# A change to a kernel

A Trainium2 kernel in raw Bass. Each change is traced through the code before it is run; then its result is given, and at the end why.

## The inputs

From the reference program:

~~~python
kernel_name = 'mk_decoder_preln_d1_seqx_r4_b5a06d'
~~~

The reference program's inputs, by name, type and shape:

~~~text
x: float32 [8, 256, 512]
ctx_1024: float32 [8, 256, 256]
fside_BxSx2_0: float32 [8, 256, 2]
L0_attn_wqkv: float32 [1536, 512]
L0_attn_wg: float32 [512, 512]
L0_attn_wo: float32 [512, 512]
L0_attn_gn_weight: float32 [8]
L0_attn_gn_bias: float32 [8]
L0_xattn_Wq: float32 [512, 512]
L0_xattn_Wkv: float32 [256, 1024]
L0_xattn_Wout: float32 [512, 512]
L0_xattn_bout: float32 [512]
L0_ffn_gate_w: float32 [8, 512]
L0_ffn_expert_fc1: float32 [8, 352, 512]
L0_ffn_expert_fc2: float32 [8, 352, 512]
L0_ffn_expert_proj: float32 [8, 512, 352]
L0_ffn_shared_fc1: float32 [1408, 512]
L0_ffn_shared_fc2: float32 [1408, 512]
L0_ffn_shared_proj: float32 [512, 1408]
L0_ffn_shared_gate_w: float32 [1, 512]
~~~

## The kernel

This version passes the check below. Parts that the changes do not touch are left out, as marked.

~~~python
from contextlib import ExitStack
import concourse.bass as bass
import numpy as np
from concourse import mybir
FP32 = mybir.dt.float32
FP32R = mybir.dt.float32r
FP16 = mybir.dt.float16
BF16 = mybir.dt.bfloat16
I32 = mybir.dt.int32
ALU = mybir.AluOpType
ACT = mybir.ActivationFunctionType
AX = mybir.AxisListType
P = 128
B, S, C = 8, 256, 512
NT = B * S // P
# ... lines 16 to 18 left out
RH, RD, ROT = 8, 64, 32
XH, XD, CTXW = 32, 16, 256
CKT = CTXW // P
E, FE, FS = 8, 352, 1408
SLOTS = (2 * NT * P + E - 1 + E * (P - 1)) // P
def as_f32(ap):
    return ap.bitcast(FP32)
def matmul3(nc, out, left, right, start, stop):
    (lh, ll), (rh, rl) = left, right
    nc.tensor.matmul(out, ll, rh, start=start, stop=False)
    nc.tensor.matmul(out, lh, rl, start=False, stop=False)
    return nc.tensor.matmul(out, lh, rh, start=False, stop=stop)
# ... lines 31 to 37 left out
class First:
    def __init__(self, nc):
        def sb(stack, name, shape, dt=FP32):
            return stack.enter_context(nc.sbuf_tensor("a_first_" + name, shape, dt))
        with ExitStack() as view:
            self.xh, self.xl = (sb(view, k, [P, KT, S], FP32R) for k in ("xh", "xl"))
            self.ch, self.cl = (sb(view, k, [P, CKT, S], FP32R) for k in ("ch", "cl"))
            self.craw = sb(view, "craw", [P, CKT, S])
            ac, hi, bs = sb(view, "ac", [P, 2, 2, S]), sb(view, "hi", [P, 2, 2, S], FP32R), sb(view, "bs", [P, 2, 2, S])
        with ExitStack() as view:
            sb(view, "under_lo", [P, 2 * KT * S + 3 * CKT * S + 2 * 4 * S])
# ... lines 49 to 62 stand in the diff
    held = []
    with ExitStack() as mem:
        def sb(name, shape, dt=FP32):
            return mem.enter_context(nc.sbuf_tensor("a_" + name, shape, dt))
        def sem(name):
            held.append(nc.alloc_semaphore("a_" + name))
            return held[-1]
        raw = table
        with nc.sbuf_tensor("a_q_hi", [P, 2, 2, S], FP32R) as q_hi:
            pass
        qT, kT = sb("qT", [P, KT, S]), sb("kT", [P, KT, S])
        wh, wl = [slots[k] for k in (0, 3, 6, 8, 2)], [slots[k] for k in (1, 4, 7, 9, 5)]
        qwh, kvh, qwl, kvl = (slots[k] for k in (0, 1, 3, 4))
# ... lines 76 to 80 left out
        first.xn = xn
# ... lines 82 to 87 left out
        with nc.sbuf_tensor("a_csr", [P, 2, NT, P], FP32) as csr:
# ... lines 89 to 92 left out
        with ExitStack() as view:
            view.enter_context(nc.sbuf_tensor("a_q_under_lo", [P, 4, 2, S], FP32))
# ... lines 95 to 112 left out
        def pb(name, shape):
            return mem.enter_context(nc.psum_tensor("a_" + name, shape, FP32))
        tp = pb("tp", [P, KT, S])
        gemm = pb("gemm", [P, 2, C])
        sc = pb("sc", [P, 2, 512])
        rt = pb("rt", [P, KT, S])
# ... lines 119 to 134 left out
        gemm_done, gemm_act = sem("gemm_done"), sem("gemm_act")
# ... lines 136 to 141 left out
        y_done, z_done, zh_done, zl_done = sem("y_done"), sem("z_done"), sem("zh_done"), sem("zl_done")
# ... lines 143 to 149 left out
        def _(sp):
# ... lines 151 to 174 left out
            for which in range(2):
                for g in range(B):
                    sp.dma_start(pack_dram[g, which, 3 * XD:3 * XD + 2, :, :, :].rearrange("r h c (a s) -> (r h c a) s", a=TB),
                                 fix[:, which, :]).then_inc(fix_out, 16)
# ... lines 179 to 184 left out
            sp.wait_ge(gemm_done, 8 * B)
            sp.dma_start(first.craw[:, :, :], ctx_dram[0, :, :, :]).then_inc(ctx0_in, 16)
            sp.wait_ge(cl0_done, 1)
            sp.dma_start(first.craw[:, :, :], ctx_dram[1, :, :, :]).then_inc(first.ctx_in, 16)
            for n in range(4):
                which, c = n // 2, n % 2
                landed = out0[max(n - 1, 0)]
                for split, done, terms in ((hi0, rh0_done, ((0, 2), (0, 1))[which]), (lo0, rl0_done, ((1,), (2,))[which])):
                    sp.wait_ge(done, n + 1)
                    for x in terms:
                        sp.dma_start(pack_dram[0, which, x * XD:(x + 1) * XD, :, c, :].rearrange("(r i) h s -> (i h) r s", r=2),
                                     as_f32(split[which][:, :, c, :])).then_inc(landed, 16)
                if n == 2:
                    sp.wait_ge(fix_out, 32 * B)
# ... lines 199 to 206 stand in the diff
            def transpose_x(b, first):
                pe.wait_ge(xn_done, b + 1)
                if not first:
                    pe.wait_ge(k_done, b)
                for t in range(TB):
                    for k in range(KT):
                        last = nc.tensor.transpose(tp[:, k, t * P:(t + 1) * P], xn[:, t, k * P:(k + 1) * P], ident[:, :])
                last.then_inc(tx_done, 1)
            def gemm_chunk(b, c, first, ks=range(KT)):
                if 0 in ks and (not first or c >= 2):
                    if first:
# ... lines 218 to 224 left out
                bank = gemm[:, c % 2, :]
# ... lines 226 to 228 left out
                if c >= 6:
# ... lines 230 to 234 left out
                    last.then_inc(gemm_done, 1)
# ... lines 236 to 258 left out
            def ret(b, p):
                pe.wait_ge(sd_done, b * 4 + p + 2)
                if p == 0:
                    pe.wait_ge(y_done, b + 1)
                for j, at, cols in ((0, slice(0, S), slice(0, S)), (1, slice(P, S), slice(S, 384))):
                    for e in range(2):
                        h = 2 * p + e
                        last = nc.tensor.matmul(rt[e * RD:(e + 1) * RD, p, at], vraw[:, j, h * RD:(h + 1) * RD],
                                                sd[:, p % 2, e, cols], start=j == 0, stop=j == 1)
                last.then_inc(ret_done, 1)
            def transpose_q(b):
# ... lines 270 to 272 left out
                for t in range(TB):
                    for k in range(KT):
                        last = nc.tensor.transpose(tp[:, k, t * P:(t + 1) * P], qk[:, 0, t, k * P:(k + 1) * P], ident[:, :])
                last.then_inc(tq_done, 1)
            def transpose_k(b):
                pe.wait_ge(rot_added, b * 4 + 4)
                pe.wait_ge(gemm_act, b * 8 + 4)
                pe.wait_ge(q_done, b + 1)
                for t in range(TB):
# ... lines 282 to 287 stand in the diff
                    pe.wait_ge(zl_done, b * 2 + 2 + half)
                    for t in range(TB):
                        if half == 0:
                            pe.wait_ge(kq_read, 3 + t)
                        for k in range(2 * half, 2 * half + 2):
                            last = matmul3(nc, gemm[:, t, :], (zh[:, k, t * P:(t + 1) * P], zl[:, k, t * P:(t + 1) * P]),
# ... lines 294 to 337 left out
            def body(b, lead):
                if lead:
                    output(b - 1)
                for p in range(KT):
                    if p == 0:
                        pe.wait_ge(xl_done, b + 2)
                    gemm_chunk(b + 1, p, False, (0, 1))
                    if p + 1 < KT:
                        scores(b, p + 1)
                    gemm_chunk(b + 1, p, False, (2, 3))
                    ret(b, p)
                gemm_chunk(b + 1, 4, False)
                transpose_q(b + 1)
                gemm_chunk(b + 1, 5, False, (0, 1))
                pe.wait_ge(gst_done, b + 1)
                nc.tensor.matmul(sc[:, 0, 0:2 * KT], blk[:, :], gm[:, :, :], start=True, stop=True).then_inc(gmm_done, 1)
                gemm_chunk(b + 1, 5, False, (2, 3))
                transpose_k(b + 1)
                gemm_chunk(b + 1, 6, False)
                transpose_x(b + 2, False)
                gemm_chunk(b + 1, 7, False)
                scores(b + 1, 0)
            def last_body(b):
# ... lines 361 to 372 left out
                nc.tensor.matmul(sc[:, 0, 0:2 * KT], blk[:, :], gm[:, :, :], start=True, stop=True).then_inc(gmm_done, 1)
                first_q(0)
                turn_table(4)
                turn_table(5)
# ... lines 377 to 390 stand in the diff
            first_turn(0).then_inc(tile_tx, 1)
            run_in(4)
            pe.wait_ge(xn_done, 1)
            first_turn(1).then_inc(tx_done, 1)
            run_in(12)
            pe.wait_ge(tile_xl, 1)
            for c in range(8):
# ... lines 398 to 400 left out
                if c == 4:
                    transpose_q(0)
                if c == 5:
                    transpose_k(0)
# ... lines 405 to 410 stand in the diff
            with pe.Fori(1, B - 2) as b:
                body(b, True)
            body(B - 2, True)
            last_body(B - 1)
        @block.vector
        def _(dve):
            def tile_at(b, t):
                return X[:, t, :] if isinstance(b, int) and b == B else X[:, b * TB + t, :]
# ... lines 419 to 435 left out
            def x_low(b, high=xh, low=xl):
                dve.wait_ge(xh_done, b + 1)
                nc.vector.tensor_tensor(low[:, :, :], tp[:, :, :], as_f32(high[:, :, :]), ALU.subtract).then_inc(xl_done, 1)
            def first_take(which, n):
                dve.wait_ge(kq_mm, 2 * which + n + 1)
# ... lines 441 to 443 left out
                src = gemm[:, n, :].rearrange("p (r s) -> p r s", s=S)
# ... lines 445 to 448 left out
            def rotate(c, gb, first=False):
# ... lines 450 to 452 left out
                t, which = c % 2, c // 2
                src = gemm[:, c % 2, :].rearrange("p (h d) -> p h d", h=RH)
# ... lines 455 to 528 left out
            def body(b, lead, base):
                own = Chain(dve, dve_own, 0 if isinstance(b, int) else OWN, b, base)
                x_low(b + 1)
                decayed(b, 0)
                cap_gate(b)
                if lead:
                    add_output(b - 1)
                decayed(b, 1)
                numerators(b)
                rotate(0, b + 1)
                decayed(b, 2)
                dve.wait_ge(d_done, b + 1)
                reciprocals((0, 1))
                rotate(1, b + 1)
                if not lead:
                    dve.wait_ge(x_in[2], 16)
                statistics(own, b + 2)
                decayed(b, 3)
                reciprocals((2, 3))
                group_stats(b, 1, 0)
                group_stats(b, 1, 1)
                rotate(2, b + 1)
                reciprocals((4, 5))
                own.step(reciprocals((6, 7)))
                rotate(3, b + 1)
                group_stats(b, 3, 2)
                own.step(group_stats(b, 3, 3))
                group_sums(own)
                gate_products(own)
                variances(own, b)
                coefficients(own, b)
                normalize(b + 2)
                dve.wait_ge(y_done, b + 2)
                dve.wait_ge(mish_done, b + 1)
                nc.vector.tensor_tensor(z[:, :, :], y[:, :, :], mish[:, :, :], ALU.mult)\
                    .then_inc(z_done, 1)
                if isinstance(b, int) and b == B - 2:
                    next_low_half(0)
                    next_low_half(1)
                return base + own.n
# ... lines 569 to 632 left out
            def first_low_x(t, high, done):
                dve.wait_ge(high, 1)
                at = slice(t * P, (t + 1) * P)
# ... lines 636 to 685 left out
        def _(act):
            def chunk_out(c, gb):
                act.wait_ge(gemm_done, gb * 8 + c + 1)
                bank = gemm[:, c % 2, :]
                if c < 4:
                    src = bank.rearrange("p (h d) -> p h d", h=RH)[:, :, ROT:RD]
                    dst = qk[:, c // 2, c % 2, :].rearrange("p (h d) -> p h d", h=RH)[:, :, ROT:RD]
                    nc.scalar.copy(dst, src).then_inc(gemm_act, 1)
                elif c < 6:
                    nc.scalar.copy(vraw[:, c - 4, :], bank).then_inc(gemm_act, 1)
                else:
                    g = 2 * (c - 6)
                    nc.scalar.copy(graw[:, g:g + 2, :].rearrange("p m s -> p (m s)"), bank).then_inc(gemm_act, 1)
            def q_out(b):
                act.wait_ge(tq_done, b + 1)
                nc.scalar.copy(qT[:, :, :], tp[:, :, :]).then_inc(q_done, 1)
            def k_out(b):
                act.wait_ge(tk_done, b + 1)
                nc.scalar.copy(kT[:, :, :], tp[:, :, :]).then_inc(k_done, 1)
            def next_high(n):
                act.wait_ge(next_in[n], 16)
                nc.scalar.copy(slots[1 - n], raw[:, n, :]).then_inc(next_done, 1)
            def normed(b):
                act.wait_ge(coef_done, b + 1)
                for m in range(KT):
                    last = nc.scalar.activation(y[:, m, :], rt[:, m, :], ACT.Identity, bias=gb[:, m:m + 1], scale=ga[:, m:m + 1])
                last.then_inc(y_done, 1)
# ... lines 713 to 721 stand in the diff
                for c in range(5):
                    chunk_out(c, b + 1)
                q_out(b + 1)
                if isinstance(b, int) and b == B - 2:
                    next_high(0)
                chunk_out(5, b + 1)
                k_out(b + 1)
                normed(b)
                if isinstance(b, int) and b == B - 2:
                    next_high(1)
                act.wait_ge(mish_done, b + 1)
                chunk_out(6, b + 1)
                act.wait_ge(z_done, b + 1)
                act.wait_ge(added, b * 2 + 1)
                for m in (slice(0, 2), slice(2, 4)):
                    nc.scalar.copy(zh[:, m, :], z[:, m, :]).then_inc(zh_done, 1)
                chunk_out(7, b + 1)
            def last_body(b):
                act.wait_ge(tx_done, B + 1)
                nc.scalar.copy(first.xh[:, :, :], tp[:, :, :]).then_inc(xh_done, 1)
                act.wait_ge(ctx0_in, 16)
                nc.scalar.copy(first.ch[:, :, :], first.craw[:, :, :]).then_inc(ch0_done, 1)
# ... lines 744 to 751 left out
                def table_out(a, z):
                    for g in range(a, z):
                        act.wait_ge(tab_mm, g + 1)
                        nc.scalar.copy(table[:, :, g * S:(g + 1) * S], tp[:, g % 2 * 2:g % 2 * 2 + 2, :]).then_inc(tab_read, 1)
# ... lines 756 to 763 left out
                for half, m in enumerate((slice(0, 2), slice(2, 4))):
                    act.wait_ge(z_done, b + 1 + half)
                    nc.scalar.copy(zh[:, m, :], z[:, m, :]).then_inc(zh_done, 1)
# ... lines 767 to 769 left out
            def high_piece(n):
                c, cols = part(n)
                act.wait_ge(raw_in[n], 16)
                nc.scalar.copy(wh[c][:, cols], raw[:, c % 2, cols]).then_inc(wh_done, 1)
            def first_high_x(t, turned, done):
                act.wait_ge(turned, 1)
                at = slice(t * P, (t + 1) * P)
                nc.scalar.copy(xh[:, :, at], (tp, rt)[t][:, :, at]).then_inc(done, 1)
# ... lines 778 to 782 left out
            chunk_out(0, 0)
            chunk_out(1, 0)
            high_piece(3)
            chunk_out(2, 0)
            chunk_out(3, 0)
            high_piece(4)
            chunk_out(4, 0)
            q_out(0)
            high_piece(5)
# ... lines 792 to 799 stand in the diff
        @block.gpsimd
        def _(pool):
            def flat(a):
                return a[:, :, :].rearrange("p m s -> p (m s)")
# ... lines 804 to 816 left out
            def first_sum(which, n):
                pool.wait_ge(kq_read, 2 * which + n + 1)
# ... lines 819 to 821 left out
            def first_low(which, n):
                pool.wait_ge(rh0_done, 2 * which + n + 1)
                nc.gpsimd.tensor_tensor(lo0[which][:, :, n, :], ac0[which][:, :, n, :], as_f32(hi0[which][:, :, n, :]), ALU.subtract)\
                    .then_inc(rl0_done, 1)
            def body(b):
                denominators(b)
                pool.wait_ge(tk_done, b + 1)
                rotated(0, b + 1)
                rotated(1, b + 1)
                root(b + 2)
                rotated(2, b + 1)
                rotated(3, b + 1)
                group_root(b)
                for half, m in enumerate((slice(0, 2), slice(2, 4))):
                    pool.wait_ge(zh_done, b * 2 + (1 + half))
                    nc.gpsimd.tensor_tensor(zl[:, m, :], z[:, m, :], as_f32(zh[:, m, :]), ALU.subtract).then_inc(zl_done, 1)
# ... lines 838 to 870 left out
def cross_attention(nc, X, Wa, Wb, first, csT, wb_dram, ctx_dram, bout_dram, pack_dram, ident, held, final, lead, ws_dram, gate_dram, const_dram, tri_dram):
    VW = 32
    HP = XH // 2
    with ExitStack() as mem:
        def sb(name, shape, dt=FP32):
            return mem.enter_context(nc.sbuf_tensor("b_" + name, shape, dt))
        def sem(name):
            return nc.alloc_semaphore("b_" + name)
        wh, wl = Wa[:, 0:3, :], Wa[:, 3:6, :]
        qT, kT = (Wb[:, 2 * n:2 * n + 2, :].rearrange("p a (m s) -> p (a m) s", s=S) for n in range(2))
        xh = sb("xh", [P, KT, S], FP32R)
        xn = sb("xn", [P, TB, C])
        ch, cl = sb("ch", [P, CKT, S], FP32R), sb("cl", [P, CKT, S], FP32R)
# ... lines 884 to 887 left out
        at = sb("at", [P, 2, S])
        attn = sb("attn", [P, TB, C])
        ah, al = xh, xl
        vn = sb("vn", [P, TB, C])
        ac = sb("ac", [P, 2, 2, S])
        with nc.sbuf_tensor("b_bs", [P, 2, 2, S], FP32) as bs:
            pass
        lo = sb("lo", [P, 2, 2, S], FP32R)
        hi = sb("hi", [P, 2, 2, S], FP32R)
# ... lines 897 to 907 left out
        def pb(name, shape):
            return mem.enter_context(nc.psum_tensor("b_" + name, shape, FP32))
        rt = pb("rt", [P, 4, 512])
# ... lines 911 to 913 left out
        raw_in, bout_in, ctx_in = sem("raw_in"), sem("bout_in"), first.ctx_in
# ... lines 915 to 917 left out
        ready, chunk_in = sem("ready"), first.chunk_in
        var_done, rstd_done, xn_done = sem("var_done"), sem("rstd_done"), sem("xn_done")
        ch_done, cl_done, fvar_done, frstd_done = sem("ch_done"), sem("cl_done"), sem("fvar_done"), sem("frstd_done")
        gm_mm, gm_read = [sem("gm_mm0"), sem("gm_mm1")], [sem("gm_read0"), sem("gm_read1")]
# ... lines 922 to 928 left out
        block = mem.enter_context(nc.Block())
# ... lines 930 to 932 left out
                (-10, "q", 0, (0, 1)), (-9, "q", 0, (2,)), (-8, "q", 0, (3,)), (-8, "q", 1, (0,)), (-7, "q", 1, (1,)), (-6, "q", 1, (2, 3)),
                (27, "o", 0, (0,)), (27, "o", 1, (0,)), (-4, "v", 0, (0, 1)), (-3, "v", 1, (0,)), (-2, "v", 1, (1,)),
                (30, "w", 0, (0, 1)), (31, "w", 0, (2, 3))]
        PARTS = {"x": 1, "k": 2, "q": 4, "v": 2, "o": 1, "w": 4}
# ... lines 937 to 942 stand in the diff
        def uses(g, what, n):
            place = [use[1:] for use in ORDER].index((what, n))
            ahead = ORDER[place][0] // T
            total, per = 0, 0
            for m, use in enumerate(ORDER):
                if m % 2 == place % 2:
                    more, done = ahead - use[0] // T + (m <= place), int(use[1] in AHEAD)
                    if isinstance(g, int):
# ... lines 951 to 953 left out
            return total if isinstance(g, int) else g * per + total
# ... lines 955 to 969 left out
        def over(engine):
            for what in ("q", "v"):
                engine.wait_ge(gm_read[BANK[what, 1]], uses(B - 1, what, 1))
        def fresh(g):
            return isinstance(g, int) and g <= 0
# ... lines 975 to 979 left out
        def _(sp):
# ... lines 981 to 983 left out
            def rotated_out(g, n):
                which, c = n // 2, n % 2
                for split, done, out, terms in ((hi, rh_done, hi_out, ((0, 2), (0, 1))[which]), (lo, rl_done, lo_out, ((1,), (2,))[which])):
                    sp.wait_ge(done, g * 4 + (n - 3))
                    sp.sem_inc(ready, 1)
                    for x in terms:
                        sp.dma_start(pack_dram[g, which, x * XD:(x + 1) * XD, :, c, :].rearrange("(r i) h s -> (i h) r s", r=2),
                                     as_f32(split[:, :, c, :])).then_inc(out[c], 16)
            def chunk(g, f):
                c = f // 2
                if f % 2 == 0 and not fresh(g):
                    sp.wait_ge(hi_out[c], g * 64)
                    sp.sem_inc(ready, 1)
                    sp.wait_ge(lo_out[c], g * 32)
                    sp.sem_inc(ready, 1)
                if fresh(g) and f == 3:
                    sp.wait_ge(cl_done, 1)
                if fresh(g) and f == 2:
                    sp.wait_ge(first.last_out, 48)
                    for n in range(2):
                        sp.wait_ge(gm_read[BANK["v", n]], uses(0, "v", n))
                if not fresh(g):
                    sp.wait_ge(st_mm, (g - 1) * HP + (4 * f + 4))
                first.load_chunk(sp, (kT, qT), pack_dram, g, f)
            def maxima(g, k):
                sp.wait_ge(mt_done, g * 4 + (k + 1))
                for c in range(2):
                    for e in range(2):
                        row = 64 * e + 48 + c
                        sp.dma_start(as_f32(qT[row:row + 1, 4 * k:4 * k + 4, :]),
                                     as_f32(mT[8 * c + e:8 * c + e + 7:2, k % 2, :])).then_inc(m_moved[k % 2], 16)
            def lead_loads():
                over(sp)
                sp.dma_start(lead.wraw[0][:, 1, :], ws_dram[0, :, :]).then_inc(lead.raw_in[0], 16)
                sp.dma_start(lead.graw[:, :, :], gate_dram).then_inc(lead.const_in, 16)
                sp.dma_start(lead.const[:, :], const_dram).then_inc(lead.const_in, 16)
                sp.dma_start(lead.tri[:, :], tri_dram).then_inc(lead.const_in, 16)
# ... lines 1021 to 1033 stand in the diff
                    for n, step in enumerate(SUMS):
                        for d in due(i, live, step + 2):
                            if not fresh(b + d):
                                rotated_out(b + d, n)
                    for f in range(4):
                        for d in due(i, live, 4 * f - 4):
# ... lines 1040 to 1045 stand in the diff
        def _(pe):
# ... lines 1047 to 1052 stand in the diff
                    pe.wait_ge(mx_done, p)
                for t in range(TB):
                    for e in range(2):
                        r = slice(64 * e, 64 * e + 3 * XD + 2)
                        last = nc.tensor.matmul(rt[:, row_bank(g, p) + e, t * S:(t + 1) * S], qT[r, p, t * P:(t + 1) * P], kT[r, p, :], start=True, stop=True)
                last.then_inc(row_mm, 1)
            def logits(g, p):
# ... lines 1060 to 1062 left out
                if fresh(g) and p == 0:
                    pe.wait_ge(mx_done, LAGS + 1)
                pe.wait_ge(e_done, g * HP + (p + 1))
                for j in range(TB):
                    for e in range(2):
                        r = slice(64 * e, 64 * e + 3 * XD + 2)
# ... lines 1069 to 1088 left out
            def turn_maxima(g, k):
                pe.wait_ge(nm_done, g * 4 + (k + 1))
                for t in range(TB):
                    last = nc.tensor.transpose(av[:, S + t * P:S + (t + 1) * P], nm[:, t, :], ident[:, :])
                last.then_inc(mt_mm, 1)
            def use(g, what, n, parts):
                bank = BANK[what, n]
# ... lines 1096 to 1143 left out
                if PARTS[what] - 1 in parts:
                    last.then_inc(gm_mm[bank], 1)
            def lead_turn(t):
                pe.wait_ge(lead.xn_done, t + 1)
                if t < 2:
                    for n in range(2):
                        pe.wait_ge(gm_read[BANK["w", n]], uses(B - 2, "w", n))
# ... lines 1151 to 1169 left out
            def lead_up():
                pe.wait_ge(lead.w_done, 1)
                for m in range(KT):
                    o = slice(m * P, (m + 1) * P)
                    matmul3(nc, lead.products[:, 0, :], (lead.w[0][:, 0, o], lead.w[0][:, 1, o]), (lead.xh[0][:, m, :], lead.xl[0][:, m, :]),
                            m == 0, m == KT - 1)
            def body(b, live):
                for i in range(T):
# ... lines 1178 to 1191 stand in the diff
                        lead_turn(i - 4)
                    if isinstance(b, int) and b == B and i == 10:
                        lead_router((0, 1))
                    for d, q in quads(i, live, LAGV):
                        values(b + d, q)
                    for step, what, n, parts in PLAN:
# ... lines 1198 to 1208 stand in the diff
        def _(dve):
            def bn_first(g):
                nc.vector.bn_stats(out=st[:, 0, :], in_=X[:, g * TB, :])
# ... lines 1212 to 1224 left out
            def take(g, what, n):
                bank = BANK[what, n]
                src = gm[:, bank, :]
                a = slice(n % 2 * P, (n % 2 + 1) * P)
                if what in ("x", "o"):
                    high, low, done, ahead = (xh, xl, xh_done, 1) if what == "x" else (ah, al, ah_done, 0)
                    dve.wait_ge(done, g * 2 + (n + 1 - 2 * ahead))
                    nc.vector.tensor_tensor(low[:, :, a], src.rearrange("p (m s) -> p m s", s=P), as_f32(high[:, :, a]), ALU.subtract)\
                        .then_inc(gm_read[bank], 1)
                elif what in ("k", "q"):
                    dve.wait_ge(gm_mm[bank], uses(g, what, n))
# ... lines 1236 to 1240 left out
                    last.then_inc(gm_read[bank], 1)
                elif what == "w":
                    dve.wait_ge(gm_mm[bank], uses(g, what, n))
# ... lines 1244 to 1260 left out
            def group(g, q, own):
                dve.wait_ge(attn_done, g * 8 + (q + 1))
                dve.wait_ge(nat_done, g * 8 + (q + 1))
                src = nat[:, 0:S].rearrange("p (q d) -> p q d", d=VW)
# ... lines 1265 to 1284 left out
            def body(b, live):
                if isinstance(b, int):
                    own = Chain(dve, dve_own, base=counted["n"])
                else:
                    own = Chain(dve, dve_own, PER, b, counted["n"] - 2 * PER)
                for i in range(T):
                    if isinstance(b, int) and b == B:
                        if i == 0:
                            lead_shift()
                        if 6 <= i < 10:
                            lead_low(i - 6)
                        if i == 14:
                            lead_low(4)
                            lead_low(5)
                    for step, what, n in ENDS:
                        for d in due(i, live, step + 1):
                            if not (fresh(b + d) and step < 0):
                                take(b + d, what, n)
                    for d, p in pairs(i, live, 0):
                        maximum(b + d, p)
                    for k in range(4):
                        for d in due(i, live, 4 * k + 3):
                            negate(b + d, k, own)
                    for d, q in quads(i, live, LAGV + 1):
                        group(b + d, q, own)
                    for d in due(i, live, -16):
                        if not fresh(b + d) and not second(b + d):
                            bn_first(b + d)
                    for d in due(i, live, -15):
                        if not fresh(b + d) and not second(b + d):
                            statistics(b + d, own)
                    for t in range(TB):
                        for d in due(i, live, -14 + t):
                            if not fresh(b + d) and not second(b + d):
                                normalize(b + d, t)
                    if not (isinstance(b, int) and b > B):
                        for d in due(i, live, 45):
                            final_first(b + d, own)
                        for d in due(i, live, 46):
                            final_statistics(b + d, own)
                if isinstance(b, int):
                    counted["n"] += own.n
                else:
                    assert own.n == PER, own.n
                    counted["n"] += (B - 3) * PER
# ... lines 1330 to 1334 left out
            def lead_low(t):
                dve.wait_ge(lead.xh_done, t + 1)
                at = slice(t % 4 * P, (t % 4 + 1) * P)
# ... lines 1338 to 1340 left out
            dve.sem_inc(mx_done, 1)
            for done in (var_done, rstd_done, xn_done):
                dve.sem_inc(done, 1)
            bodies(dve, body)
        @block.scalar
        def _(act):
            def take(g, what, n):
                bank = BANK[what, n]
                src = gm[:, bank, :]
                a = slice(n % 2 * P, (n % 2 + 1) * P)
                if what in ("x", "o", "v"):
                    act.wait_ge(gm_mm[bank], uses(g, what, n))
                if what == "x":
                    if n == 0 and not (isinstance(g, int) and g < 3):
                        for t in range(TB):
                            act.wait_ge(gm_mm[BANK["w", t]], uses(g - 3, "w", t))
                    if n == 0 and second(g):
                        act.wait_ge(first.last_out, 48)
                    nc.scalar.copy(xh[:, :, a], src.rearrange("p (m s) -> p m s", s=P)).then_inc(xh_done, 1)
                elif what == "o":
                    if n == 0 and not (isinstance(g, int) and g + 2 >= B):
                        for c in range(2):
                            act.wait_ge(gm_mm[BANK["q", c]], uses(g + 2, "q", c))
                    nc.scalar.copy(ah[:, :, a], src.rearrange("p (m s) -> p m s", s=P)).then_inc(ah_done, 1)
                elif what == "v":
                    if not fresh(g):
                        act.wait_ge(v_read, g)
                    nc.scalar.copy(vn[:, n, :], src).then_inc(gm_read[bank], 1)
            def high_context(g):
                act.wait_ge(ctx_in, g * 16)
                landed = first.craw if second(g) else craw
                nc.scalar.copy(ch[:, :, :], landed[:, :, :]).then_inc(ch_done, 1)
            def high_rows(g, n):
                act.wait_ge(summed, g * 4 + (n - 3))
                if not (second(g) and n < 2):
                    act.wait_ge(hi_out[n % 2], g * 64 + (-32 if n >= 2 else -64))
                nc.scalar.copy(hi[:, :, n % 2, :], ac[:, :, n % 2, :]).then_inc(rh_done, 1)
            def maxima_out(g, k):
                act.wait_ge(mt_mm, g * 4 + (k + 1))
                if not (fresh(g) and k < 2):
                    act.wait_ge(m_moved[k % 2], g * 128 + k // 2 * 64)
                nc.scalar.copy(mT[:, k % 2, :], av[0:32, S:2 * S]).then_inc(mt_done, 1)
            def values_out(g, q):
                act.wait_ge(av_done, g * 8 + (q + 3))
                nc.scalar.copy(at[:, q % 2, :], av[:, 0:S]).then_inc(at_done, 1)
            def exponentials(g, p):
# ... lines 1387 to 1390 left out
                nc.scalar.activation(pf[:, s:s + 2, :], rt[:, 2:4, :], ACT.Exp, scale=XD ** -0.5, bias=zero[:, :]).then_inc(e_done, 1)
# ... lines 1392 to 1396 left out
            def lead_high(t):
                act.wait_ge(lead.tx_done, t + 1)
                at = slice(t % 4 * P, (t % 4 + 1) * P)
                turned = (gm[:, t % 2, :] if t < 4 else lead.products[:, 2 + t % 2, :]).rearrange("p (m s) -> p m s", s=P)
                nc.scalar.copy(lead.xh[t // 4][:, :, at], turned).then_inc(lead.xh_done, 1)
            def body(b, live):
                for i in range(T):
                    if isinstance(b, int) and b == 0:
                        if i == 12:
                            act.wait_ge(raw_in, 16)
                            nc.scalar.copy(wh[:, 2, :], raw[:, :]).then_inc(wh_done, 1)
                        if i in (1, 2):
                            take(0, "v", i - 1)
                    if isinstance(b, int) and b == B:
                        if 1 <= i < 5:
                            lead_normal(i - 1)
                        if 5 <= i < 9:
                            lead_high(i - 5)
                        if i == 0:
                            act.wait_ge(lead.const_in, 48)
                            nc.scalar.copy(lead.gwh[:, :, :], lead.graw[:, :, :]).then_inc(lead.gwh_done, 1)
                    for step, what, n in ENDS:
                        for d in due(i, live, step + 1):
                            if not (fresh(b + d) and step < 0):
                                take(b + d, what, n)
                    for d in due(i, live, -16):
                        if not fresh(b + d):
                            high_context(b + d)
                    for d, p in pairs(i, live, LAGS):
                        exponentials(b + d, p)
                    for n, step in enumerate(SUMS):
                        for d in due(i, live, step + 1):
                            if not fresh(b + d):
                                high_rows(b + d, n)
                    for k in range(4):
                        for d in due(i, live, 4 * k + 4):
                            maxima_out(b + d, k)
                    for d, q in quads(i, live, LAGV):
                        values_out(b + d, q)
                    if isinstance(b, int) and b == B and i == 9:
                        for t in range(4, 8):
                            lead_normal(t)
                    if isinstance(b, int) and b == B and i == 13:
                        lead_high(4)
                        lead_high(5)
# ... lines 1442 to 1444 left out
        def _(pool):
# ... lines 1446 to 1452 left out
            def low_context(g):
                pool.wait_ge(ch_done, g)
                landed = first.craw if second(g) else craw
                nc.gpsimd.tensor_tensor(cl[:, :, :], landed[:, :, :], as_f32(ch[:, :, :]), ALU.subtract).then_inc(cl_done, 1)
            def sum_rows(g, n):
                use = ROTATED[n]
                pool.wait_ge(gm_read[BANK[use]], uses(g, *use))
# ... lines 1460 to 1462 left out
            def low_rows(g, n):
                pool.wait_ge(rh_done, g * 4 + (n - 3))
                c = n % 2
                nc.gpsimd.tensor_tensor(lo[:, :, c, :], ac[:, :, c, :], as_f32(hi[:, :, c, :]), ALU.subtract).then_inc(rl_done, 1)
            def copy_values(g):
                for t in range(TB):
                    pool.wait_ge(gm_read[BANK["v", t]], uses(g, "v", t))
                if not fresh(g):
                    pool.wait_ge(av_done, g * 8 + 2)
                nc.gpsimd.tensor_tensor(vp[:, :, 0:XD], vn[:, :, :].rearrange("p t (h d) -> p (t h) d", d=XD),
                                        zero[:, :].rearrange("p (a b) -> p a b", b=1).to_broadcast([P, TB * XH, XD]), ALU.add).then_inc(v_read, 1)
# ... lines 1474 to 1481 left out
            def lead_split(k):
# ... lines 1483 to 1486 left out
                nc.gpsimd.tensor_tensor(w_k[:, 1, :], raw_k[:, 1, :], as_f32(w_k[:, 0, :]), ALU.subtract).then_inc(lead.w_done, 1)
            def body(b, live):
                for i in range(T):
                    if isinstance(b, int) and b == B and i == 0:
                        pool.wait_ge(nm_done, 4 * B)
                        lead_split(0)
                        pool.wait_ge(lead.gwh_done, 1)
# ... lines 1494 to 1500 stand in the diff
                        nc.gpsimd.memset(vp[:, :, XD:XD + 1], 1.0).then_inc(presets, 1)
                    for d in due(i, live, -16):
                        if not fresh(b + d):
                            low_context(b + d)
                    for d in due(i, live, -15):
                        if not fresh(b + d) and not second(b + d):
                            root(b + d)
                    if not (isinstance(b, int) and b > B):
                        for d in due(i, live, 47):
                            final_root(b + d)
                    for n, step in enumerate(SUMS):
                        for d in due(i, live, step + 1):
                            if not fresh(b + d):
                                low_rows(b + d, n)
                        for d in due(i, live, step):
                            if not fresh(b + d):
                                sum_rows(b + d, n)
                    for d in due(i, live, 1):
                        add_bias(b + d)
                    for d in due(i, live, 9):
                        copy_values(b + d)
                    if isinstance(b, int) and b == 0 and i == 13:
                        pool.wait_ge(wh_done, 1)
                        nc.gpsimd.tensor_tensor(wl[:, 2, :], raw[:, :], as_f32(wh[:, 2, :]), ALU.subtract).then_inc(wl_done, 1)
# ... lines 1525 to 1527 left out
            pool.sem_inc(e_done, 1)
            pool.sem_inc(av_done, 2)
            pool.sem_inc(attn_done, 1)
            nc.clear_and_free_semaphores(held)
            bodies(pool, body)
class Lead:
    def __init__(self, nc):
        def sb(stack, name, shape, dt=FP32):
            return stack.enter_context(nc.sbuf_tensor("c_" + name, shape, dt))
# ... lines 1537 to 1551 left out
            sb(view, "first", [P, NT, C])
# ... lines 1553 to 1559 left out
        with nc.psum_tensor("c_lead", [P, 4, C], FP32) as products:
            self.products = products
        self.raw_in = [nc.alloc_semaphore("c_raw_in%d" % k) for k in range(3)]
        (self.const_in, self.high_done, self.w_done, self.gwh_done, self.gwl_done, self.shift_done, self.xn_done,
         self.tx_done, self.xh_done, self.xl_done) = (
            nc.alloc_semaphore("c_" + k) for k in ("const_in", "high_done", "w_done", "gwh_done", "gwl_done", "shift_done", "xn_done",
                                                   "tx_done", "xh_done", "xl_done"))
def feed_forward(nc, X, final, row_tables, lead, ws_dram, we_dram, ident, out_dram):
# ... lines 1568 to 1572 left out
    NOW = STEPS - HELD * G
# ... lines 1574 to 1576 left out
    EW = UP + PJ
    PW = 3 * C
    RING = 3
# ... lines 1580 to 1582 left out
    with ExitStack() as mem:
        def sb(name, shape, dt=FP32, stack=mem):
            return stack.enter_context(nc.sbuf_tensor("c_" + name, shape, dt))
        def pb(name, shape, stack=mem):
            return stack.enter_context(nc.psum_tensor("c_" + name, shape, FP32))
        def sem(name):
            return nc.alloc_semaphore("c_" + name)
# ... lines 1590 to 1638 left out
        with ExitStack() as view:
            rt = pb("rt", [P, 4, P], view)
# ... lines 1641 to 1790 left out
        def _(dve):
# ... lines 1792 to 1796 left out
            count, weight = const[:, 72:112], const[:, 112:152]
            def low_x(a, b):
                for t in range(a, b):
                    dve.wait_ge(xh_done, t + 1)
                    at = slice(t % 4 * P, (t % 4 + 1) * P)
# ... lines 1802 to 1851 left out
            def positions():
                at = base[:, :].rearrange("p (o e) -> p o e", o=1).to_broadcast([P, NT, E])
# ... lines 1854 to 1871 left out
            def hidden(n):
                dve.wait_ge(s_done, n + 1)
                into = s[:, n % 2, :] if n < NOW else held_raw(n)
# ... lines 1875 to 2108 left out
        def _(pe):
# ... lines 2110 to 2193 left out
            def expert_up(n, half):
# ... lines 2195 to 2202 left out
                at = ((owner + 2) % RING) * (2 * EW)
# ... lines 2204 to 2218 left out
            def expert_down(n):
# ... lines 2220 to 2224 left out
                at = ((owner + 2) % RING) * (2 * EW)
# ... lines 2226 to 2327 left out
def decoder_layer(nc, ins, out_dram):
    with ExitStack() as mem:
        X = mem.enter_context(nc.sbuf_tensor("residual", [P, NT, C], FP32))
        ident = mem.enter_context(nc.sbuf_tensor("identity", [P, P], FP32))
# ... lines 2332 to 2335 left out
        with ExitStack() as attn:
            table = attn.enter_context(nc.sbuf_tensor("table", [P, 2, NT * P], FP32))
            Wa = attn.enter_context(nc.sbuf_tensor("weights_a", [P, 6, 2048], FP32R))
            first = First(nc)
            Wb = attn.enter_context(nc.sbuf_tensor("weights_b", [P, 4, 2048], FP32R))
            packs = [Wb[:, 2 * n:2 * n + 2, :].rearrange("p a (m s) -> p (a m) s", s=S) for n in (1, 0)]
# ... lines 2342 to 2361 left out
~~~

## The check

Each version is built for the chip and then run in the instruction-level simulator with its race detector on. The run must end, and the outputs must be finite and agree with the reference within bounds. A version can fail by a data race, a semaphore race, a deadlock, NaN or inf, wrong values, a read of memory that it has not written, or a refusal by the build. The simulator fills memory that was never written with NaN and refuses most reads of bytes that still belong to an earlier tile. The race detector takes semaphore waits and drains, with what follows from them, as order. Queue order serves between TensorE's matmuls and transposes, except in the row-tile case below; on another engine it does not order a compute instruction's write after an earlier compute instruction's read, whatever the distance. It also counts as data races, when nothing orders them, two engines on one PSUM bank and 32-partition quadrant, reads included; two matmuls from different row tiles of one tiling mode into one bank and quadrant; and two Pool instructions in which different Q7 cores both read or both write the same 16 partitions, the cores being counted from each operand's start partition. A wait on an engine's compute instruction covers its earlier compute instructions. Most reads of SBUF or PSUM bytes last written under another tensor's name are refused, padding included.

## Change 1, to the kernel above

~~~diff
--- before.py
+++ after.py
@@ -49,14 +49,18 @@
             lo = sb(view, "lo", [P, 2, 2, S], FP32R)
         self.kset = [ac, hi, bs, lo]
         self.xn = None
+        self.v_bank = 1
         self.chunk_in = [nc.alloc_semaphore("b_chunk_in%d" % f) for f in range(4)]
         self.ctx_in, self.last_out = nc.alloc_semaphore("b_ctx_in"), nc.alloc_semaphore("b_last_out")
+        self.rest_in = nc.alloc_semaphore("b_rest_in")
     def load_chunk(self, sp, packs, pack_dram, g, f):
+        self.load_pairs(sp, packs, pack_dram, g, f, 0, 4, self.chunk_in[f])
+    def load_pairs(self, sp, packs, pack_dram, g, f, lo, hi, landed):
         for e in range(2):
-            at = slice(f % 2 * 8 + e, f % 2 * 8 + 8, 2)
+            at = slice(f % 2 * 8 + 2 * lo + e, f % 2 * 8 + 2 * hi, 2)
             for which, packed in enumerate(packs):
-                sp.dma_start(as_f32(packed[64 * e:64 * e + 3 * XD + 2, 4 * f:4 * f + 4, :]), pack_dram[g, which, :, at, f // 2, :])\
-                    .then_inc(self.chunk_in[f], 16)
+                sp.dma_start(as_f32(packed[64 * e:64 * e + 3 * XD + 2, 4 * f + lo:4 * f + hi, :]), pack_dram[g, which, :, at, f // 2, :])\
+                    .then_inc(landed, 16)
 def retention(nc, X, slots, first, packs, table, x_dram, wa_dram, decay_dram, rot_dram, gn_dram, blk_dram, ident, ident_dram,
               wb_dram, ctx_dram, pos_dram, freq_dram, pack_dram, zero_dram, row_tables):
     TWO_PI = 2.0 * np.pi
@@ -199,8 +203,8 @@
                     sp.wait_ge(kq_mm, 4)
                     sp.wait_ge(out0[0], 96)
                     sp.wait_ge(out0[1], 48)
-                    first.load_chunk(sp, packs, pack_dram, 0, 0)
-            first.load_chunk(sp, packs, pack_dram, 0, 1)
+                    first.load_pairs(sp, packs, pack_dram, 0, 0, 0, 1, first.chunk_in[0])
+                    first.load_pairs(sp, packs, pack_dram, 0, 0, 1, 4, first.rest_in)
             sp.wait_ge(filled, 32 * SLOTS)
         @block.tensor
         def _(pe):
@@ -282,6 +286,12 @@
                     for k in range(KT):
                         last = nc.tensor.transpose(tp[:, k, t * P:(t + 1) * P], qk[:, 1, t, k * P:(k + 1) * P], ident[:, :])
                 last.then_inc(tk_done, 1)
+            def first_v():
+                pe.wait_ge(y_done, B + 1)
+                into = rt[:, 2 * first.v_bank:2 * first.v_bank + 2, :].rearrange("p k s -> p (k s)")
+                for m in range(CKT):
+                    o = (2 * m + 1) * C
+                    matmul3(nc, into, (first.ch[:, m, 0:P], first.cl[:, m, 0:P]), (kvh[:, o:o + C], kvl[:, o:o + C]), m == 0, m == CKT - 1)
             def last_output(b):
                 for half in range(2):
                     pe.wait_ge(zh_done, b * 2 + 1 + half)
@@ -377,14 +387,15 @@
                 first_q(1)
                 turn_table(6)
                 turn_table(7)
+                first_v()
                 last_output(b)
             def first_turn(t):
                 for k in range(KT):
                     last = nc.tensor.transpose((tp, rt)[t][:, k, t * P:(t + 1) * P], xn[:, t, k * P:(k + 1) * P], ident[:, :])
                 return last
-            def run_in(count):
+            def run_in(count, into=gemm[:, 1, 0:P]):
                 for k in range(count):
-                    nc.tensor.transpose(gemm[:, 1, 0:P], ident[:, :], ident[:, :])
+                    nc.tensor.transpose(into, ident[:, :], ident[:, :])
             pe.wait_ge(ident_in, 16)
             run_in(8)
             pe.wait_ge(tile_xn, 1)
@@ -405,6 +416,7 @@
                 if c == 6:
                     transpose_x(1, False)
             scores(0, 0, True)
+            run_in(16, rt[:, 0, 0:P])
             pe.wait_ge(wl_done, NPIECE)
             pe.wait_ge(const_in, 48)
             body(0, False)
@@ -713,9 +725,13 @@
             def first_high(which, n):
                 act.wait_ge(summed0, 2 * which + n + 1)
                 nc.scalar.copy(hi0[which][:, :, n, :], ac0[which][:, :, n, :]).then_inc(rh0_done, 1)
-            def body(b):
+            def body(b, gate=False):
                 act.wait_ge(tx_done, b + 2)
+                if gate:
+                    act.wait_ge(gemm_done, 8)
                 nc.scalar.copy(xh[:, :, :], tp[:, :, :]).then_inc(xh_done, 1)
+                if gate:
+                    chunk_out(7, b)
                 act.wait_ge(gc_done, b + 1)
                 act.wait_ge(zl_done, b * 2 + 1)
                 nc.scalar.activation(u[:, :, :], gc[:, :, :], ACT.Exp).then_inc(u_done, 1)
@@ -792,8 +808,8 @@
             chunk_out(5, 0)
             k_out(0)
             chunk_out(6, 0)
-            chunk_out(7, 0)
-            with act.Fori(0, B - 2) as b:
+            body(0, True)
+            with act.Fori(1, B - 2) as b:
                 body(b)
             body(B - 2)
             last_body(B - 1)
@@ -937,6 +953,7 @@
         ORDER = [use[:3] for use in PLAN if 0 in use[3]]
         ENDS = [use[:3] for use in PLAN if PARTS[use[1]] - 1 in use[3]]
         BANK = {use[1:]: n % 2 for n, use in enumerate(ORDER)}
+        assert BANK["v", 0] == first.v_bank
         AHEAD = ("x", "k", "q")
         ROTATED = (("k", 0), ("k", 1), ("q", 0), ("q", 1))
         SUMS = (-12, -10, -7, -5)
@@ -1021,13 +1038,13 @@
                 sp.dma_start(lead.wraw[1][:, 1, :], ws_dram[1, :, :]).then_inc(lead.raw_in[1], 16)
             def body(b, live):
                 for i in range(T):
-                    if isinstance(b, int) and b == B - 1 and i == 1:
-                        lead_loads()
                     if isinstance(b, int) and b == 0 and i == 3:
                         sp.dma_start(raw[:, :], wb_dram[2, :, :]).then_inc(raw_in, 16)
                     for k in range(4):
                         for d in due(i, live, 4 * k + 5):
                             maxima(b + d, k)
+                    if isinstance(b, int) and b == B - 1 and i == 1:
+                        lead_loads()
                     for d in due(i, live, -14):
                         if not (isinstance(b, int) and (b + d + 1 >= B or b + d == 0)):
                             context(b + (d + 1))
@@ -1040,6 +1057,7 @@
                             if f >= 2 or not fresh(b + d):
                                 chunk(b + d, f)
             sp.dma_start(bout[:, :], bout_dram).then_inc(bout_in, 16)
+            first.load_chunk(sp, (kT, qT), pack_dram, 0, 1)
             bodies(sp, body)
             sp.wait_ge(ctx_in, 16 * B)
         @block.tensor
@@ -1047,6 +1065,8 @@
             def rows(g, p):
                 if p % 4 == 0:
                     pe.wait_ge(chunk_in[p // 4], g * 64 + 64)
+                if fresh(g) and p == 1:
+                    pe.wait_ge(first.rest_in, 64)
                 if not (fresh(g) and p < LAGS):
                     pe.wait_ge(mx_done, g * HP + (p + 1))
                 elif p >= 2:
@@ -1178,14 +1198,15 @@
                     for d, p in pairs(i, live, 0):
                         rows(b + d, p)
                     if isinstance(b, int) and b == 0 and i < 2:
-                        use(0, "v", i, (0, 1))
+                        use(0, "v", 1, (i,))
                     for d, p in pairs(i, live, LAGS):
                         logits(b + d, p)
                     for d, q in quads(i, live, LAGV + 1):
                         turn_values(b + d, q)
                     for k in range(4):
                         for d in due(i, live, 4 * k + 4):
-                            turn_maxima(b + d, k)
+                            if not (fresh(b + d) and k == 0):
+                                turn_maxima(b + d, k)
                         for d in due(i, live, 4 * k + 5):
                             pe.wait_ge(mt_done, (b + d) * 4 + (k + 1))
                     if isinstance(b, int) and b == B and 4 <= i < 8:
@@ -1198,11 +1219,14 @@
                         for d in due(i, live, step):
                             if not (fresh(b + d) and step < 0):
                                 use(b + d, what, n, parts)
+                    if isinstance(b, int) and b == 0 and i == 4:
+                        turn_maxima(0, 0)
                     if isinstance(b, int) and b == B and i == 11:
                         lead_router((2, 3))
                     if isinstance(b, int) and b == B and i == 12:
                         lead_turn_later(4)
                         lead_turn_later(5)
+            pe.sem_inc(gm_mm[first.v_bank], 1)
             bodies(pe, body)
             lead_up()
         @block.vector
@@ -1494,7 +1518,7 @@
                         nc.gpsimd.tensor_tensor(lead.gwl[:, :, :], lead.graw[:, :, :], as_f32(lead.gwh[:, :, :]), ALU.subtract)\
                             .then_inc(lead.gwl_done, 1)
                         lead_split(1)
-                    if isinstance(b, int) and b == 0 and i == 6:
+                    if isinstance(b, int) and b == 0 and i == 2:
                         pool.wait_ge(first.last_out, 48)
                         nc.gpsimd.memset(vp[:, :, :], 0.0).then_inc(presets, 1)
                         pool.wait_ge(presets, 4)
~~~

### Trace

1. Hunks in order.
- `First`: new `v_bank = 1`, semaphore `rest_in`, `load_pairs` with a pair range `lo..hi`.
- Retention SP: chunk 0 split into pair 0 (`chunk_in[0]`) and pairs 1..3 (`rest_in`); chunk 1 load removed.
- New `first_v`: matmuls into `rt[:, 2:4, :]` of retention, behind `y_done >= B + 1`.
- `first_v()` called in `last_body`; `run_in` gets a target.
- `run_in(16, rt[:, 0, 0:P])` after `scores(0, 0, True)`.
- ScalarE `body(0, True)`: `chunk_out(7, 0)` moves behind the `xh` copy; new wait `gemm_done >= 8`.
- Assert on `BANK["v", 0]`.
- Cross SP: `lead_loads` after `maxima`; chunk 1 load at the start.
- Cross PE: wait on `rest_in`; `use(0, "v", 1, (i,))`; `turn_maxima(0, 0)` later; `sem_inc(gm_mm[1], 1)`.
- Pool: `vp` memsets at `i == 2`.

2. `load_pairs` indices. With `lo=0, hi=4`, `at` is `slice(base+e, base+8, 2)` and the destination `4f:4f+4`, the old form. For f=0, `(0,1)`: heads `slice(e, 2, 2)` = head e, destination column 0. For `(1,4)`: `slice(2+e, 8, 2)` = three heads, destination 1:4. Shapes match at 1 and 3. Each call issues 2 x 2 DMAs of 16, so 64. `chunk_in[0]` reaches 64 for `rows(0, 0)`, and `rest_in` reaches 64 for `rows(0, 1)`. Pairs 2 and 3 follow on the PE queue behind that wait. For g=1, `chunk` adds 64 to `chunk_in[0]`, giving 128 = `1*64+64`. Both loads sit behind `kq_mm >= 4` and the two `out0` waits. `rest_in` is allocated outside `held`, so `clear_and_free_semaphores(held)` leaves it.

3. Chunk 1 at the start of cross attention. It reads `pack_dram[0, :, :, 8:16, 0]`, with `f // 2 = 0`, so c = 0. Those stores are n = 0 and n = 2, with `landed = out0[0]` and `out0[1]`, counts 48 of the 96 and 48. SP waited for `out0[0] >= 96`, `out0[1] >= 48` and `fix_out` earlier on its own stream. The destination `(kT, qT)` is `Wb` halves (1, 0), the same order as `packs`. The DMA is later than before, and `rows(0, 4)` waits `chunk_in[1] >= 64`.

4. The assert. PLAN's head is left out. From the printed tail, ORDER runs q0, q1, o0, o1, v0, v1, w0; BANK of v0 depends on the number of earlier entries. With `PARTS` x of two tiles and k of two chunks, four entries precede and v0 has place 8, bank 0; any `w` 1 entry in the unseen head makes it place 9, bank 1. `uses(g - 3, "w", t)` for t in `range(TB)` needs a `("w", 1)` entry, and the printed tail has none, so it stands in the head: x0, x1, k0, k1, w1 give five, v0 is place 9, bank 1. The assert holds on that count.

5. `first_v` writes which bank? In retention `tp` [P,4,256] fp32 is 4 KiB, banks 0-1; `gemm` 2-3; `sc` 4-5; `rt` 6-7. `rt[:, 2:4, :]` is 512 fp32, bank 7, one bank per matmul. In cross attention `rt` [P,4,512] takes banks 0-3; the allocations of `gm`, `av`, `nat` are left out. With `av` and `nat` at one bank each, `gm` is either 6-7, 5-6 or 4-5, and only 6-7 puts `gm[:, 1]` on bank 7.

6. Order before `first_v`. `normed(b)` reads `rt` and raises `y_done`. `ret(b, 0)` waits `y_done >= b + 1`, so one preset exists and `normed(7)` brings it to 9 = `B + 1`. Its last activation covers the earlier ones. DVE `group_stats` reads of `rt` precede `coefficients`, and `normed` waits `coef_done`. `first.ch`, `cl`, `kvh`, `kvl` were used by the earlier K projection on PE; its waits are left out. The first matmul has `start=True`, clearing bank 7.

7. Completion of `first_v`. It carries no increment. `pe.sem_inc(gm_mm[1], 1)` stands in for it. The Trainium skill, page "PSUM — Partial Sum Buffer", warns that a sequencer increment is no completion signal. `last_output` follows on PE and its matmuls complete in program order, and a block end lies between; the block's exit is not printed. The count is right: v0 gave bank 1 one increment, v1 gives bank 0 one at part `PARTS - 1 = 1`, at i = 1, before `take(0, "v", 1)` at i = 2.

8. Under which name is the bank read? `take(0, "v", 0)` at i = 1 runs `nc.scalar.copy(vn[:, 0, :], src)` with `src = gm[:, 1, :]`, a tensor of cross attention named with `b_`. The old code wrote it by `use(0, "v", 0, (0, 1))` at i = 0. That call is gone, and PLAN's v0 at step -4 is skipped for fresh g by `fresh(b + d) and step < 0`. The last writer of those bytes is `first_v` through `a_rt`. Could a write under `b_gm` to bank 1 come first? A use of bank 1 for g = 1 would overwrite the values, and its wait on `gm_read[1]` counts v0's read, so none precedes. The check refuses most reads of bytes last written under another tensor's name. If `gm[:, 1]` is not bank 7, its bytes were last written as `a_sc`, `a_gemm` or `a_rt` all the same, and the refusal stands. The lead of the feed-forward keeps its own `c_lead` tensor for such a handover; no shared tensor is made here. This read fails.

9. `run_in(16, rt[:, 0, 0:P])`, bank 6. The earlier readers of `rt` are `first_high_x(1)` on ScalarE and `first_low_x(1)` on DVE, across both banks. PE's token-tile-1 chunks need that low half; the wait is in lines left out, and `gemm_chunk(0, 1)` cannot be right without it. The next writer `ret(0, 0)` is on PE with `start` at j = 0, so the identity is overwritten. fp32 transposes into PSUM are legal.

10. ScalarE `body(0, True)`. `gemm_done >= 8` keeps the `xh` overwrite behind chunk 7's reads, the order that `chunk_out(7, 0)` used to give. PE issues chunks 0..7 before anything that needs `xh_done` for batch 1, so no cycle forms. `gemm_act` still counts 8 before `chunk_out(0, 1)`. `gemm_chunk(1, 1)` reuses bank 1 behind a wait that is left out. `Fori(1, 6)` with `body(0)` and `body(6)` covers 0..6.

11. Small moves. `turn_maxima(0, 0)` stays in i = 4, after the PLAN uses, and `mt_done` is awaited at i = 5. `lead_loads` only swaps with `maxima` in one step. The `vp` memset keeps `last_out >= 48`, raised by DMAs of retention, which need nothing from Pool at i >= 2.

12. Weighing. Step 8 is certain on every schedule: the first `v` copy of cross attention reads `gm` bytes written under a retention name. The bare `sem_inc` of step 7 is a possible race at the same read, likely closed by the block end. The assert is expected to hold. The forecast is a refused read of another tensor's bytes.

Verdict before the run: it reads memory that it has not written, or goes out of bounds (chance of passing: 22 in 100).

### Result

The version read memory that it had not written, or went out of bounds.

~~~text
RuntimeError: Attempt to read data for psum tensor b_gm (id: 9) accessed memory that's potentially conflicting with
  - a_rt (line 118, 
~~~

## Trying a fix

Step 8 found this: `b_gm` (id: 9) is the `src` of the first `v` copy, and `a_rt` (line 118, where the message is cut) is the tensor `first_v` wrote. The repair must give writer and reader one handle, as `lead.products` does.

~~~diff
--- before.py
+++ after.py
@@ -121,4 +121,5 @@
         sc = pb("sc", [P, 2, 512])
         rt = pb("rt", [P, KT, S])
+        first.v_sum = rt[:, 2 * first.v_bank:2 * first.v_bank + 2, :].rearrange("p k s -> p (k s)")
         ctx0_in, ch0_done, cl0_done = sem("ctx0_in"), sem("ch0_done"), sem("cl0_done")
         next_low, kq_mm, kq_read = sem("next_low"), sem("kq_mm"), sem("kq_read")
@@ -289,8 +290,7 @@
             def first_v():
                 pe.wait_ge(y_done, B + 1)
-                into = rt[:, 2 * first.v_bank:2 * first.v_bank + 2, :].rearrange("p k s -> p (k s)")
                 for m in range(CKT):
                     o = (2 * m + 1) * C
-                    matmul3(nc, into, (first.ch[:, m, 0:P], first.cl[:, m, 0:P]), (kvh[:, o:o + C], kvl[:, o:o + C]), m == 0, m == CKT - 1)
+                    matmul3(nc, first.v_sum, (first.ch[:, m, 0:P], first.cl[:, m, 0:P]), (kvh[:, o:o + C], kvl[:, o:o + C]), m == 0, m == CKT - 1)
             def last_output(b):
                 for half in range(2):
@@ -1390,5 +1390,5 @@
                     if not fresh(g):
                         act.wait_ge(v_read, g)
-                    nc.scalar.copy(vn[:, n, :], src).then_inc(gm_read[bank], 1)
+                    nc.scalar.copy(vn[:, n, :], first.v_sum if fresh(g) and n == 0 else src).then_inc(gm_read[bank], 1)
             def high_context(g):
                 act.wait_ge(ctx_in, g * 16)
~~~

`first_v` and the copy for g = 0, n = 0 now name the same bytes through `a_rt`; every later `v` copy still reads `gm`. Semaphore counts and memory totals stay. The risks are the bare `sem_inc` on `gm_mm[1]`, which needs the end of the block for its order, and the unprinted place of `gm`: if its bank 1 is not bank 7, its semaphores do not guard the sum. The message points to `a_rt`, so success is likelier. Chance of passing: 74 in 100.

The patched version passed the check.

The run confirms that the refusal is gone and that nothing else fails the check; the patched version was not run on a chip. The patch adds no wait and gives up no part of the change. `first_v` writes the same addresses as before. If `gm[:, 1, :]` is bank 7, which left-out lines decide, the copy reads the same bytes too, and only the check is quieted. The bare `pe.sem_inc(gm_mm[first.v_bank], 1)` remains, and this run does not prove it safe on a chip.

## Why change 1 failed

The deciding rule is the check's: most reads of SBUF or PSUM bytes last written under another tensor's name are refused. Before the change, `use(0, "v", 0, (0, 1))` wrote the tile through `gm`, so writer and reader shared a name. The repair changes a single read, the `v` copy for g = 0 and n = 0, and the refusal is gone; that identifies the read.

The allocation of `gm` is left out, but the index `2 * first.v_bank` suggests that `gm[:, 1, :]` is bank 7. The failing copy then reads the right bytes and only the checker objects: the Trainium skill, page "PSUM — Partial Sum Buffer", says that PSUM data persists and that aliasing tensors share the physical bank's state. Not run on a chip.

The trace in hindsight. Step 8 decided it, by the real cause.

Several steps rested on left-out lines: step 4 on PLAN's head, step 5 on the place of `gm`, step 7 on the block's exit, step 8 on the `gm_read` wait inside `use`, steps 6, 9 and 10 on PE waits, and step 11 on who raises `last_out`.

The result settles the assert, since the build went through. The name `a_rt` rules out `gm` at banks 4-5, where bank 5 is `a_sc`. It does not choose between banks 5-6 and 6-7.

The possible race at the same read, the bare `pe.sem_inc(gm_mm[first.v_bank], 1)` of step 7, stays in the patched version. The race detector accepted it there, which settles nothing about the chip.

To carry over. When a write is moved into an earlier phase and its result is left in on-chip memory for a later phase, check that each read of those bytes names the tensor through which they were last written. An address shared by two allocations is not enough for this check.
